# Two-layer graph network with neighbour aggregation, layer normalisation and spectral diffusion

A Trainium2 kernel in raw Bass, and a series of changes to it. Each change is traced through the code, then its result is given.

The list `ITEMS` fixes one order of work for all engines: "T" items build the first layer's aggregation, "A" items multiply a finished block into the spectral sums in `spec`, and "Z" items form the second layer's result. The sync queue loads 2048-column chunks into the eight slots of `raw`; ScalarE writes the high half of each split to `hi`, VectorE or GpSimd writes the remainder to `lo`, and TensorE adds three products of high and low parts in PSUM. Each "A" product lands in one of the two banks of `part`, and `add_part` on VectorE adds it to `spec`. On each engine the pattern `BODY` runs 14 times, in a loop except for the sync queue's first pass, followed by `LAST_BODY`, a tail and, on all but GpSimd, a final loop. Only semaphore counts such as `s_hi`, `s_lo`, `s_lo_pool`, `s_half`, `s_added` and `s_y` order the engines.

## The inputs

The reference program's inputs, by name, type and shape:

~~~text
x: float32 [8192, 128]
adj: float32 [8192, 8192]
L0_gnn_kernel: float32 [128, 128]
L0_gnn_bias: float32 [128]
L0_gnn_beta: float32 [8192]
L1_gnn_edge_index: int32 [2, 100]
L1_gnn_L: float32 [2, 2]
L1_gnn_mass: float32 [8192]
L1_gnn_evals0: float32 [64]
L1_gnn_evals1: float32 [128]
L1_gnn_diffusion_time: float32 [2, 128]
~~~

## The kernel

This version passes the check below.

~~~python
from contextlib import ExitStack
import concourse.bass as bass
from concourse import mybir
F32 = mybir.dt.float32
F32R = mybir.dt.float32r
ALU = mybir.AluOpType
ACT = mybir.ActivationFunctionType
AX = mybir.AxisListType
P = 128
N = 8192
F = 128
W = 512
TILES = N // P
BLOCKS = N // W
SUB = W // P
CHUNK = SUB * W
HALF = CHUNK // 2
RAW = 8
SPLIT = 4
LEAD = 3
HELD = 2
EPS = 1e-5
LATER = RAW - HELD - LEAD
BODY = [("A", c) for c in range(HELD)]
for i in range(BLOCKS - LEAD - HELD):
    BODY += [("A", HELD + i), ("T", LEAD + i)] if HELD + i < BLOCKS - LATER else [("T", LEAD + i)]
BODY += [("A", c) for c in range(BLOCKS - LEAD, BLOCKS - LATER)]
BODY += [("T", t) for t in range(BLOCKS - HELD, BLOCKS)]
BODY += [("A", BLOCKS - 3), ("T", 0), ("A", BLOCKS - 2), ("A", BLOCKS - 1)] + [("T", t) for t in range(1, LEAD)]
LAST_BODY = [("A", c) for c in range(HELD)]
for i in range(BLOCKS - LEAD - HELD):
    LAST_BODY += [None if i < LEAD else ("A", HELD + i - LEAD), ("T", LEAD + i)]
LAST_BODY += [("T", t) for t in range(BLOCKS - HELD, BLOCKS)]
LAST_BODY += [("A", c) for c in range(BLOCKS - (RAW - HELD), BLOCKS)]
assert BODY.index(("T", BLOCKS - HELD)) == LAST_BODY.index(("T", BLOCKS - HELD)) and len(LAST_BODY) == len(BODY)
L = len(BODY)
assert L == 2 * BLOCKS and BODY.index(("T", BLOCKS - HELD)) + RAW == L and L % RAW == 0
GAP_HEAD = RAW - HELD - LEAD
HEAD = BLOCKS + GAP_HEAD + LEAD
PASSES = BLOCKS - 2
LAST = HEAD + PASSES * L
TAIL = LAST + L
FINAL = TAIL + BLOCKS
ITEMS = [("T", t) for t in range(BLOCKS)] + [None] * GAP_HEAD + [("T", t) for t in range(LEAD)]
ITEMS += BODY * PASSES + LAST_BODY
ITEMS += [("A", c) for c in range(BLOCKS)] + [("Z", g) for g in range(BLOCKS * BLOCKS)]
def is_loaded(n):
    return ITEMS[n] is not None and not (ITEMS[n][0] == "A" and ITEMS[n][1] < HELD)
def is_turned(item):
    return item[0] == "T" and item[1] >= BLOCKS - HELD
LOADS = [sum(is_loaded(n) for n in range(at % RAW, at + 1, RAW)) for at in range(len(ITEMS))]
def running(marks):
    counts, count = [], 0
    for mark in marks:
        count += bool(mark)
        counts.append(count)
    return counts
STEPS = running(item is not None and item[0] == "T" and not is_turned(item) for item in ITEMS)
GPSIMD_LOW = {("A", c) for c in (1, 14, 15)}
BY_GPSIMD = [h == 1 and n < TAIL and ITEMS[n] in GPSIMD_LOW for n in range(len(ITEMS)) for h in range(2)]
LOW_GPSIMD = running(BY_GPSIMD)
LOW_VECTOR = running(ITEMS[u // 2] is not None and not BY_GPSIMD[u] for u in range(len(BY_GPSIMD)))
def missing_after(n):
    count = 0
    while n + 1 + count < len(ITEMS) and ITEMS[n + 1 + count] is None:
        count += 1
    return count
def build(nc, adj_t, adj_n, x_tiles, x_blocks, beta_mass, gnn_kernel, bias, evals0, evals1, times, x1_store, out):
    with ExitStack() as ctx:
        def sb(name, shape, dt=F32):
            return ctx.enter_context(nc.sbuf_tensor(name, shape, dt))
        def pb(name, shape):
            return ctx.enter_context(nc.psum_tensor(name, shape, F32))
        def sem(name):
            return ctx.enter_context(nc.semaphore(name))
        raw = sb("raw", [P, RAW, CHUNK])
        hi = sb("hi", [P, SPLIT, HALF], F32R)
        lo = sb("lo", [P, SPLIT, HALF], F32R)
        w_hi = sb("w_hi", [P, TILES * F], F32R)
        w_lo = sb("w_lo", [P, TILES * F], F32R)
        spec = sb("spec", [P, N])
        y_hi = sb("y_hi", [P, W], F32R)
        y_lo = sb("y_lo", [P, W], F32R)
        xi = sb("xi", [P, W])
        work = sb("work", [P, W])
        rows = sb("rows", [P, 2 * W])
        held_sums = sb("held_sums", [P, SUB, HELD])
        unused = sb("unused", [P, W], mybir.dt.bfloat16)
        k_sb = sb("k_sb", [P, F])
        bias_sb = sb("bias_sb", [P, F])
        ident = sb("ident", [P, P])
        ones = sb("ones", [P, 1])
        t_sb = sb("t_sb", [P, 2])
        bm = sb("bm", [P, 2 * SUB])
        e0 = xi[:, 0:TILES]
        e1 = xi[:, TILES:TILES + P]
        deg = sb("deg", [P, SUB])
        deg_held = sb("deg_held", [P, SUB])
        inv = sb("inv", [P, SUB])
        stats = sb("stats", [P, SUB, 6])
        mean = sb("mean", [P, SUB])
        gap = sb("gap", [P, SUB])
        var = sb("var", [P, SUB])
        root = sb("root", [P, SUB])
        quot = sb("quot", [P, SUB])
        rstd = sb("rstd", [P, SUB])
        shift = sb("shift", [P, SUB])
        res_t = spec[:, 0:2 * W].rearrange("p (b w) -> p b w", b=2)
        x1_in = spec[:, 2 * W:4 * W].rearrange("p (b w) -> p b w", b=2)
        fin = spec[:, 4 * W:6 * W].rearrange("p (b w) -> p b w", b=2)
        acc = pb("acc", [P, W])
        part = pb("part", [P, 2, W])
        turned = pb("turned", [P, 4, W])
        kout = pb("kout", [P, W])
        degp = turned[:, 3, 0:SUB]
        acc_end = [acc, kout]
        s_raw = [sem(f"s_raw{i}") for i in range(RAW)]
        s_hi = sem("s_hi")
        s_lo = sem("s_lo")
        s_lo_pool = sem("s_lo_pool")
        s_half = sem("s_half")
        s_rows = sem("s_rows")
        s_x = [sem(f"s_quarter{i}") for i in range(4)]
        s_whi = sem("s_whi")
        s_wlo = sem("s_wlo")
        s_zero = sem("s_zero")
        s_deg = sem("s_deg")
        s_share = sem("s_share")
        s_held = sem("s_held")
        s_xb = sem("s_xb")
        s_turn = sem("s_turn")
        s_evals = sem("s_evals")
        s_const = sem("s_const")
        s_ones = sem("s_ones")
        s_ident = sem("s_ident")
        s_negt = sem("s_negt")
        s_exp = sem("s_exp")
        s_xi = sem("s_xi")
        s_diag = sem("s_diag")
        s_agg = sem("s_agg")
        s_aggc = sem("s_aggc")
        s_kout = sem("s_kout")
        s_dve = sem("s_dve")
        s_var = sem("s_var")
        s_root = sem("s_root")
        s_y = sem("s_y")
        s_x1 = sem("s_x1")
        s_added = sem("s_added")
        s_norm = sem("s_norm")
        s_xn = sem("s_xn")
        s_yhi = sem("s_yhi")
        s_coef = sem("s_coef")
        s_zt = sem("s_zt")
        s_zhi = sem("s_zhi")
        s_zlo = sem("s_zlo")
        s_res = sem("s_res")
        s_rt = sem("s_rt")
        s_x1in = [sem("s_x1in0"), sem("s_x1in1")]
        s_sum = sem("s_sum")
        s_fin = sem("s_fin")
        s_out = sem("s_out")
        CONSTS = 3
        CHAIN = 11
        CHAIN_END = 8
        FEATURES_AT = BODY.index(("T", 0)) - 1
        CHAIN_AT = L - 4, L - 3, L - 2
        BIAS_AT = FEATURES_AT
        TURN_AT, SUM_AT, ROOT_AT, OUT_AT = 3, 6, 8, 11
        Z_TURN, Z_SPLIT = 11, 14
        out_blocks = out.rearrange("(b k p) f -> b p k f", k=SUB, p=P)
        block = ctx.enter_context(nc.Block())
        def landed(eng, q, m):
            per_pass = 0 if isinstance(m, int) else LOADS[q + L] - LOADS[q]
            eng.wait_ge(s_raw[q % RAW], m * (16 * per_pass) + 16 * LOADS[q])
        def halves(q, m, h):
            return m * (2 * L) + 2 * q + h + 1
        def turns(q, m, h):
            count = sum(item is not None and is_turned(item) for item in ITEMS[:q])
            return m * (2 * HELD) + 2 * count + h + 1
        def wait_low(eng, q, m, h):
            u = 2 * q + h
            done, counts = (s_lo_pool, LOW_GPSIMD) if BY_GPSIMD[u] else (s_lo, LOW_VECTOR)
            per_pass = 0 if isinstance(m, int) else counts[u + 2 * L] - counts[u]
            eng.wait_ge(done, m * per_pass + counts[u])
        def step_for(q, h):
            return 1 + (2 * missing_after(q) if h else 0)
        @block.sync
        def _(sp):
            def load(src, index, q, m):
                in_loop = not isinstance(m, int)
                before = (q + L if in_loop else q) - RAW
                while before >= 0 and ITEMS[before] is None:
                    before -= RAW
                if before >= 0:
                    u = 2 * before + 1
                    if ITEMS[before][0] == "T":
                        done, count, per_pass = s_rows, 2 * STEPS[before], 2 * (BLOCKS - HELD)
                    elif BY_GPSIMD[u]:
                        done, count, per_pass = s_lo_pool, LOW_GPSIMD[u], len(GPSIMD_LOW)
                    elif before < TAIL:
                        done, count, per_pass = s_lo, LOW_VECTOR[u], 2 * L - len(GPSIMD_LOW)
                    else:
                        done, count, per_pass = s_lo, LOW_VECTOR[u], 2 * L
                    sp.wait_ge(done, m * per_pass + count - per_pass if in_loop else count)
                sp.dma_start(raw[:, q % RAW, :], src[bass.ds(index, 1), :, :].rearrange("a p n -> p (a n)"))\
                  .then_inc(s_raw[q % RAW], 16)
            def load_step(t, block_at, q, m):
                if t < BLOCKS - HELD:
                    load(adj_t, block_at + t + HELD, q, m)
                else:
                    load(adj_n, block_at + t + HELD - BLOCKS, q, m)
            for n in range(HEAD):
                if n < 4:
                    quarter = slice(n * N // 4, (n + 1) * N // 4)
                    sp.dma_start(spec[:, quarter], x_tiles[:, quarter]).then_inc(s_x[n], 16)
                if ITEMS[n] is not None:
                    load_step(ITEMS[n][1], BLOCKS * (n >= BLOCKS), n, 0)
            def one_pass(order, q0, m, block_at):
                for q, item in enumerate(order):
                    if item is None:
                        continue
                    kind, t = item
                    if kind == "A":
                        if t >= HELD:
                            load(adj_n, block_at + t, q0 + q, m)
                    else:
                        load_step(t, block_at + (BLOCKS if t >= LEAD else 2 * BLOCKS), q0 + q, m)
            one_pass(BODY, HEAD, 0, 0)
            with sp.Fori(1, PASSES) as m:
                one_pass(BODY, HEAD, m, m * BLOCKS)
            one_pass(LAST_BODY, LAST, 0, PASSES * BLOCKS)
            for c in range(HELD, BLOCKS):
                load(adj_n, (BLOCKS - 1) * BLOCKS + c, TAIL + c, 0)
            def final(q0, m, first):
                for g in range(BLOCKS):
                    load(adj_t, m * (2 * BLOCKS) + first + g, q0 + g, m)
            final(FINAL, 0, 0)
            with sp.Fori(0, (BLOCKS - 2) // 2) as m:
                final(FINAL + BLOCKS, m, BLOCKS)
                final(FINAL + 2 * BLOCKS, m, 2 * BLOCKS)
            final(FINAL + (BLOCKS - 1) * BLOCKS, 0, (BLOCKS - 1) * BLOCKS)
            sp.wait_ge(s_out, 16 * BLOCKS)
            sp.wait_ge(s_x1, 16 * BLOCKS)
        @block.gpsimd
        def _(pool):
            nc.gpsimd.memset(ones[:, :], 1.0).then_inc(s_ones, 1)
            nc.gpsimd.memset(ident[:, :], 0.0).then_inc(s_ident, 1)
            pool.wait_ge(s_ident, 1)
            nc.gpsimd.affine_select(out=ident[:, :], in_=ident[:, :], compare_op=ALU.not_equal, fill=1.0,
                                    base=0, pattern=[[-1, P]], channel_multiplier=1).then_inc(s_ident, 1)
            def add_rows(t, q, m, s):
                landed(pool, q, m)
                before = m * (2 * (BLOCKS - HELD)) + 2 * (STEPS[q] - 1)
                head = isinstance(m, int) and m + s == 0
                first, second = raw[:, q % RAW, 0:HALF], raw[:, q % RAW, HALF:CHUNK]
                if t == 0:
                    if not head:
                        pool.wait_ge(s_deg, m + s)
                    wait_low(pool, q, m, 1)
                    nc.gpsimd.tensor_tensor(rows[:, :], first, second, ALU.add).then_inc(s_rows, 2)
                    return
                pool.wait_ge(s_rows, before)
                nc.gpsimd.tensor_tensor(rows[:, :], rows[:, :], first, ALU.add).then_inc(s_rows, 1)
                pool.wait_ge(s_rows, before + 1)
                wait_low(pool, q, m, 1)
                if head:
                    pool.wait_ge(s_share, t)
                    nc.gpsimd.tensor_tensor(rows[:, 0:W], rows[:, 0:W], second[:, 0:W], ALU.add).then_inc(s_rows, 1)
                else:
                    nc.gpsimd.tensor_tensor(rows[:, :], rows[:, :], second, ALU.add).then_inc(s_rows, 1)
            def low(q, m):
                pool.wait_ge(s_hi, halves(q, m, 1))
                wait_low(pool, q, m, 0)
                u = 2 * q + 1
                nc.gpsimd.tensor_tensor(lo[:, u % SPLIT, :], raw[:, q % RAW, HALF:CHUNK],
                                        hi[:, u % SPLIT, :].bitcast(F32), ALU.subtract).then_inc(s_lo_pool, 1)
            def add_bias(m, s):
                pool.wait_ge(s_agg, m + s + 1)
                nc.gpsimd.tensor_tensor(xi[:, :].rearrange("p (k f) -> p k f", f=F),
                                        xi[:, :].rearrange("p (k f) -> p k f", f=F),
                                        bias_sb[:, :].unsqueeze(1).to_broadcast([P, SUB, F]), ALU.add).then_inc(s_xb, 1)
            pool.wait_ge(s_const, 16 * CONSTS)
            for n in range(HEAD):
                if ITEMS[n] is not None and not is_turned(ITEMS[n]):
                    add_rows(ITEMS[n][1], n, 0, n // BLOCKS)
                if n == BLOCKS:
                    add_bias(0, 0)
            def one_pass(order, q0, m, s):
                for q, item in enumerate(order):
                    if item is not None and item[0] == "T" and not is_turned(item):
                        t = item[1]
                        add_rows(t, q0 + q, m, s + (0 if t >= LEAD else 1))
                    if item in GPSIMD_LOW:
                        low(q0 + q, m)
                    if q == BIAS_AT:
                        add_bias(m, s)
            with pool.Fori(0, PASSES) as m:
                one_pass(BODY, HEAD, m, 1)
            one_pass(LAST_BODY, LAST, 0, BLOCKS - 1)
            pool.wait_ge(s_exp, 2)
            pool.wait_ge(s_y, BLOCKS)
            for c in range(BLOCKS):
                if c:
                    pool.wait_ge(s_coef, 2 * c)
                nc.gpsimd.tensor_tensor(rows[:, 0:W].rearrange("p (k f) -> p k f", f=P),
                                        e1.unsqueeze(1).to_broadcast([P, SUB, P]),
                                        e0[:, c * SUB:(c + 1) * SUB].unsqueeze(2).to_broadcast([P, SUB, P]),
                                        ALU.mult).then_inc(s_coef, 1)
                pool.wait_ge(s_coef, 2 * c + 1)
                pool.wait_ge(s_added, (BLOCKS - 1) * BLOCKS + c + 2)
                nc.gpsimd.tensor_tensor(spec[:, c * W:(c + 1) * W], rows[:, 0:W], spec[:, c * W:(c + 1) * W],
                                        ALU.mult).then_inc(s_coef, 1)
        @block.scalar
        def _(act):
            act.dma_start(k_sb[:, :], gnn_kernel).then_inc(s_const, 16)
            act.dma_start(bias_sb[:, :], bias.partition_broadcast(P)).then_inc(s_const, 16)
            act.dma_start(t_sb[:, :], times).then_inc(s_const, 16)
            def split(q, m, item, between=None):
                turn = is_turned(item)
                if not turn:
                    landed(act, q, m)
                for h in range(2):
                    if not (isinstance(m, int) and 2 * q + h < SPLIT):
                        act.wait_ge(s_half, halves(q, m, h) - SPLIT)
                    if turn:
                        act.wait_ge(s_turn, turns(q, m, h))
                        src = turned[:, 2 * h:2 * h + 2, :].rearrange("p a w -> p (a w)")
                    else:
                        src = raw[:, q % RAW, h * HALF:(h + 1) * HALF]
                    nc.scalar.activation(hi[:, (2 * q + h) % SPLIT, :], src, ACT.Copy).then_inc(s_hi, step_for(q, h))
                    if h == 0 and between is not None:
                        between()
                    if sums:
                        held_row_sum(m, *sums.pop(0))
                if turn:
                    sums.extend((q, item[1] - BLOCKS + HELD, k) for k in range(SUB))
                    held_row_sum(m, *sums.pop(0))
            sums = []
            def held_row_sum(m, q, i, k):
                before = SUB * sum(item is not None and is_turned(item) for item in ITEMS[:q]) + k
                if before > 0:
                    act.wait_ge(s_held, m * (SUB * HELD) + before)
                nc.scalar.activation(unused[:, :], raw[:, q % RAW, k * W:(k + 1) * W], ACT.Copy,
                                     accum_out=held_sums[:, k, i:i + 1]).then_inc(s_held, 1)
            def load_block(m, s):
                if not (isinstance(m, int) and s + m == 0):
                    act.wait_ge(s_y, m + s)
                act.dma_start(xi[:, :], x_blocks[bass.ds(m + s, 1), :, :].rearrange("a p n -> p (a n)"))\
                   .then_inc(s_xi, 16)
                act.dma_start(bm[:, :], beta_mass[bass.ds(m + s, 1), :, :].rearrange("a p n -> p (a n)"))\
                   .then_inc(s_xi, 16)
            def diag(m, s):
                act.wait_ge(s_xi, m * 32 + 32 * (s + 1))
                if not (isinstance(m, int) and s + m == 0):
                    act.wait_ge(s_x1, m * 16 + 16 * s)
                for k in range(SUB):
                    nc.scalar.activation(work[:, k * P:(k + 1) * P], ident[:, :], ACT.Copy,
                                         scale=bm[:, k:k + 1]).then_inc(s_diag, 1)
            def copy_agg(m, s, bank):
                act.wait_ge(s_agg, m + s + 1)
                nc.scalar.activation(work[:, :], bank, ACT.Copy).then_inc(s_aggc, 1)
            def take_root(m, nth):
                act.wait_ge(s_var, m + nth + 1)
                nc.scalar.activation(root[:, :], var[:, :], ACT.Sqrt).then_inc(s_root, 1)
            def normalise(m, s):
                act.wait_ge(s_norm, m + s + 1)
                for k in range(SUB):
                    cols = slice(k * F, (k + 1) * F)
                    nc.scalar.activation(work[:, cols], work[:, cols], ACT.Identity, scale=rstd[:, k:k + 1],
                                         bias=shift[:, k:k + 1]).then_inc(s_xn, 1)
            def mass_high(m, s, last_a):
                act.wait_ge(s_xn, m * SUB + SUB * (s + 1))
                if last_a is not None:
                    act.wait_ge(s_half, last_a)
                for k in range(SUB):
                    cols = slice(k * F, (k + 1) * F)
                    nc.scalar.activation(y_hi[:, cols], work[:, cols], ACT.Copy, scale=bm[:, SUB + k:SUB + k + 1])\
                      .then_inc(s_yhi, 1)
            def store_x1(m, s):
                act.wait_ge(s_y, m + s + 1)
                act.dma_start(x1_store[bass.ds(m + s, 1), :, :].rearrange("a p n -> p (a n)"), work[:, :])\
                   .then_inc(s_x1, 16)
            load_block(0, 0)
            for n in range(HEAD):
                if n < 4:
                    quarter = slice(n * N // 4, (n + 1) * N // 4)
                    act.wait_ge(s_x[n], 16)
                    nc.scalar.activation(w_hi[:, quarter], spec[:, quarter], ACT.Copy).then_inc(s_whi, 1)
                if ITEMS[n] is not None:
                    split(n, 0, ITEMS[n])
                if 7 <= n < 7 + N // HALF:
                    if n == 7:
                        act.wait_ge(s_wlo, 4)
                    here = spec[:, (n - 7) * HALF:(n - 6) * HALF]
                    nc.scalar.activation(here, here, ACT.Copy, scale=0.0)\
                      .then_inc(s_zero if n < 6 + N // HALF else s_added, 1)
                if n == 4:
                    act.wait_ge(s_ident, 2)
                    diag(0, 0)
                if n == HEAD - 2:
                    copy_agg(0, 0, part[:, 0, :])
            while sums:
                held_row_sum(0, *sums.pop(0))
            take_root(0, 0)
            normalise(0, 0)
            mass_high(0, 0, None)
            def one_pass(order, q0, m, s):
                for q, item in enumerate(order):
                    between = None
                    if q == L - 1 and item == BODY[-1]:
                        between = lambda: mass_high(m, s + 1, halves(q0 + BODY.index(("A", BLOCKS - 1)), m, 1))
                    if item is not None:
                        split(q0 + q, m, item, between)
                    if q == 4:
                        store_x1(m, s)
                        load_block(m, s + 1)
                    if q == 10:
                        diag(m, s + 1)
                    if q == FEATURES_AT + 1:
                        copy_agg(m, s + 1, acc[:, :])
                    if q == L - 3:
                        take_root(m, s + 1)
                    if q == L - 2:
                        normalise(m, s + 1)
                if order is LAST_BODY:
                    mass_high(m, s + 1, halves(q0 + L - 1, m, 1))
                assert not sums
            with act.Fori(0, PASSES) as m:
                one_pass(BODY, HEAD, m, 0)
            one_pass(LAST_BODY, LAST, 0, PASSES)
            def split_z(c):
                act.wait_ge(s_zt, c + 1)
                nc.scalar.activation(w_hi[:, c * W:(c + 1) * W], turned[:, c % 4, :], ACT.Copy).then_inc(s_zhi, 1)
            for e in range(2 * BLOCKS):
                split(TAIL + e, 0, ITEMS[TAIL + e])
                if e == 0:
                    store_x1(0, BLOCKS - 1)
                    act.dma_start(e0, evals0.partition_broadcast(P)).then_inc(s_evals, 16)
                    act.dma_start(e1, evals1.partition_broadcast(P)).then_inc(s_evals, 16)
                if e == 1:
                    act.wait_ge(s_negt, 1)
                    act.wait_ge(s_evals, 32)
                    nc.scalar.activation(e0, e0, ACT.Exp, scale=t_sb[:, 0:1]).then_inc(s_exp, 1)
                    nc.scalar.activation(e1, e1, ACT.Exp, scale=t_sb[:, 1:2]).then_inc(s_exp, 1)
                if 0 <= e - Z_SPLIT < BLOCKS:
                    split_z(e - Z_SPLIT)
            def finish(g, m, j, b):
                if g == 0:
                    if j == 0:
                        act.wait_ge(s_zt, BLOCKS)
                        act.wait_ge(s_x1, 16 * BLOCKS)
                    act.dma_start(x1_in[:, b, :], x1_store[bass.ds(m * 2 + j, 1), :, :]
                                  .rearrange("a p n -> p (a n)")).then_inc(s_x1in[b], 16)
                if g == 1:
                    act.wait_ge(s_half, halves(FINAL + (j + 1) * BLOCKS - 1, m, 1))
                    nc.scalar.activation(res_t[:, b, :], acc_end[b][:, :], ACT.Copy).then_inc(s_res, 1)
                if g == ROOT_AT:
                    take_root(m * 2, BLOCKS + j)
                if g == OUT_AT:
                    act.wait_ge(s_fin, m * 2 + j + 1)
                    act.dma_start(out_blocks[bass.ds(m * 2 + j, 1), :, :, :].rearrange("a p k f -> (a p) k f"),
                                  fin[:, b, :].rearrange("p (k f) -> p k f", f=F)).then_inc(s_out, 16)
                if g == BLOCKS - 1:
                    act.wait_ge(s_out, m * 32 + 16 * (j + 1))
            def final(q0, m, j, b):
                for g in range(BLOCKS):
                    split(q0 + g, m, ("Z", g))
                    finish(g, m, j, b)
            with act.Fori(0, (BLOCKS - 2) // 2) as m:
                final(FINAL + BLOCKS, m, 0, 0)
                final(FINAL + 2 * BLOCKS, m, 1, 1)
            final(FINAL + (BLOCKS - 1) * BLOCKS, 0, BLOCKS - 2, 0)
            for g in range(BLOCKS):
                finish(g, 0, BLOCKS - 1, 1)
        @block.vector
        def _(dve):
            chain = [0]
            def link(ins, base):
                chain[0] += 1
                ins.then_inc(s_dve, 1)
                dve.wait_ge(s_dve, base + chain[0])
            def split(q, m, item, between=None):
                for h in range(2):
                    if h == 1 and between is not None:
                        between()
                    if BY_GPSIMD[2 * q + h]:
                        continue
                    dve.wait_ge(s_hi, halves(q, m, h))
                    if is_turned(item):
                        src = turned[:, 2 * h:2 * h + 2, :].rearrange("p a w -> p (a w)")
                    else:
                        src = raw[:, q % RAW, h * HALF:(h + 1) * HALF]
                    nc.vector.tensor_tensor(lo[:, (2 * q + h) % SPLIT, :], src,
                                            hi[:, (2 * q + h) % SPLIT, :].bitcast(F32), ALU.subtract)\
                      .then_inc(s_lo, 1)
            def add_part(m, s, c, q):
                dve.wait_ge(s_half, halves(q, m, 1))
                if True:
                    dve.wait_ge(s_added, m * BLOCKS + s * BLOCKS + c + 1)
                here = spec[:, (c % BLOCKS) * W:(c % BLOCKS + 1) * W]
                nc.vector.tensor_tensor(here, part[:, c % 2, :], here, ALU.add).then_inc(s_added, 1)
            def statistics(src, base):
                for k in range(SUB):
                    ins = nc.vector.bn_stats(stats[:, k, :], src[:, k * F:(k + 1) * F])
                link(ins, base)
                nc.vector.tensor_tensor(mean[:, :], stats[:, :, 1], stats[:, :, 4], ALU.add)
                nc.vector.tensor_tensor(gap[:, :], stats[:, :, 1], stats[:, :, 4], ALU.subtract)
                link(nc.vector.tensor_tensor(var[:, :], stats[:, :, 2], stats[:, :, 5], ALU.add), base)
                nc.vector.tensor_scalar(mean[:, :], mean[:, :], 0.5, None, ALU.mult)
                nc.vector.tensor_scalar(var[:, :], var[:, :], 1.0 / F, EPS, ALU.mult, ALU.add)
                link(nc.vector.scalar_tensor_tensor(out=quot[:, :], in0=gap[:, :], scalar=0.25, in1=gap[:, :],
                                                    op0=ALU.mult, op1=ALU.mult), base)
                nc.vector.tensor_tensor(var[:, :], var[:, :], quot[:, :], ALU.add).then_inc(s_var, 1)
            def reciprocal_root(m, nth, base):
                dve.wait_ge(s_root, m + nth + 1)
                link(nc.vector.reciprocal(rstd[:, :], root[:, :]), base)
                link(nc.vector.scalar_tensor_tensor(out=quot[:, :], in0=var[:, :], scalar=0.5, in1=rstd[:, :],
                                                    op0=ALU.mult, op1=ALU.mult), base)
                link(nc.vector.scalar_tensor_tensor(out=quot[:, :], in0=root[:, :], scalar=0.5, in1=quot[:, :],
                                                    op0=ALU.mult, op1=ALU.add), base)
                link(nc.vector.reciprocal(rstd[:, :], quot[:, :]), base)
            def centre(dst, src, k):
                return nc.vector.tensor_scalar(dst[:, k * F:(k + 1) * F], src[:, k * F:(k + 1) * F],
                                               mean[:, k:k + 1], rstd[:, k:k + 1], ALU.subtract, ALU.mult)
            def layer0(m, s):
                chain[0] = 0
                base = m * CHAIN + s * CHAIN
                dve.wait_ge(s_deg, m + s + 1)
                dve.wait_ge(s_xi, m * 32 + 32 * (s + 1))
                dve.wait_ge(s_held, m * (SUB * HELD) + SUB * HELD * (s + 1))
                nc.vector.tensor_reduce(deg_held[:, :], held_sums[:, :, :], AX.X, ALU.add)
                link(nc.vector.tensor_tensor(deg[:, :], degp, bm[:, 0:SUB], ALU.add), base)
                link(nc.vector.tensor_tensor(deg[:, :], deg[:, :], deg_held[:, :], ALU.add), base)
                link(nc.vector.reciprocal(inv[:, :], deg[:, :]), base)
            def layer0_sum(m, s):
                base = m * CHAIN + s * CHAIN
                dve.wait_ge(s_kout, m + s + 1)
                dve.wait_ge(s_xb, m + s + 1)
                for k in range(SUB):
                    cols = slice(k * F, (k + 1) * F)
                    ins = nc.vector.scalar_tensor_tensor(out=work[:, cols], in0=kout[:, cols], scalar=inv[:, k:k + 1],
                                                         in1=xi[:, cols], op0=ALU.mult, op1=ALU.add)
                link(ins, base)
                statistics(work, base)
            def layer0_normalise(m, s):
                base = m * CHAIN + s * CHAIN
                reciprocal_root(m, s, base)
                nc.vector.scalar_tensor_tensor(out=shift[:, :], in0=mean[:, :], scalar=-1.0, in1=rstd[:, :],
                                               op0=ALU.mult, op1=ALU.mult).then_inc(s_norm, 1)
            def layer0_mass(m, s):
                dve.wait_ge(s_yhi, m * SUB + SUB * (s + 1))
                for k in range(SUB):
                    cols = slice(k * F, (k + 1) * F)
                    ins = nc.vector.scalar_tensor_tensor(out=y_lo[:, cols], in0=work[:, cols],
                                                         scalar=bm[:, SUB + k:SUB + k + 1],
                                                         in1=y_hi[:, cols].bitcast(F32),
                                                         op0=ALU.mult, op1=ALU.subtract)
                ins.then_inc(s_y, 1)
                assert chain[0] == CHAIN
            LAYER0 = [layer0, layer0_sum, layer0_normalise, layer0_mass]
            dve.wait_ge(s_const, 16 * CONSTS)
            nc.vector.tensor_scalar(t_sb[:, :], t_sb[:, :], -1.0, None, ALU.mult).then_inc(s_negt, 1)
            for n in range(HEAD):
                if n < 4:
                    quarter = slice(n * N // 4, (n + 1) * N // 4)
                    dve.wait_ge(s_whi, n + 1)
                    nc.vector.tensor_tensor(w_lo[:, quarter], spec[:, quarter], w_hi[:, quarter].bitcast(F32),
                                            ALU.subtract).then_inc(s_wlo, 1)
                if ITEMS[n] is not None:
                    split(n, 0, ITEMS[n])
                if 1 <= n < BLOCKS - HELD:
                    tile = raw[:, n % RAW, (SUB - 1) * W:SUB * W]
                    if n == 1:
                        nc.vector.tensor_copy(kout[:, :], tile).then_inc(s_share, 1)
                    else:
                        dve.wait_ge(s_share, n - 1)
                        nc.vector.tensor_tensor(kout[:, :], kout[:, :], tile, ALU.add).then_inc(s_share, 1)
                if n == BLOCKS - 1:
                    dve.wait_ge(s_rows, 2 * (BLOCKS - HELD))
                    dve.wait_ge(s_share, BLOCKS - HELD - 1)
                    nc.vector.tensor_tensor(rows[:, W:2 * W], rows[:, W:2 * W], kout[:, :], ALU.add)\
                      .then_inc(s_share, 1)
            for part_of in LAYER0:
                part_of(0, 0)
            dve.wait_ge(s_zero, N // HALF - 1)
            def one_pass(order, q0, m, s):
                for q, item in enumerate(order):
                    if q in CHAIN_AT:
                        LAYER0[CHAIN_AT.index(q)](m, s + 1)
                    between = None
                    if q == L - 1 and item == BODY[-1]:
                        between = lambda: layer0_mass(m, s + 1)
                    if item is not None:
                        split(q0 + q, m, item, between)
                    if q >= 2 and order[q - 2] is not None and order[q - 2][0] == "A":
                        add_part(m, s, order[q - 2][1], q0 + q - 2)
                for q in range(len(order) - 2, len(order)):
                    if order[q][0] == "A":
                        add_part(m, s, order[q][1], q0 + q)
                if order is LAST_BODY:
                    layer0_mass(m, s + 1)
            with dve.Fori(0, PASSES) as m:
                one_pass(BODY, HEAD, m, 0)
            one_pass(LAST_BODY, LAST, 0, PASSES)
            for e in range(2 * BLOCKS):
                split(TAIL + e, 0, ITEMS[TAIL + e])
                if 0 <= e - 2 < BLOCKS:
                    add_part(0, BLOCKS - 1, e - 2, TAIL + e - 2)
                if 0 <= e - Z_SPLIT < BLOCKS:
                    c = e - Z_SPLIT
                    dve.wait_ge(s_zhi, c + 1)
                    nc.vector.tensor_tensor(w_lo[:, c * W:(c + 1) * W], turned[:, c % 4, :],
                                            w_hi[:, c * W:(c + 1) * W].bitcast(F32), ALU.subtract).then_inc(s_zlo, 1)
            def finish(g, m, j, b):
                base = BLOCKS * CHAIN + m * (2 * CHAIN_END) + j * CHAIN_END
                if g == SUM_AT:
                    chain[0] = 0
                    dve.wait_ge(s_rt, m * 2 + j + 1)
                    dve.wait_ge(s_x1in[b], m * 16 + 16 * (j // 2 + 1))
                    link(nc.vector.tensor_tensor(x1_in[:, b, :], turned[:, 2 + b, :], x1_in[:, b, :], ALU.add), base)
                    statistics(x1_in[:, b, :], base)
                if g == ROOT_AT:
                    reciprocal_root(m * 2, BLOCKS + j, base)
                    for k in range(SUB):
                        ins = centre(fin[:, b, :], x1_in[:, b, :], k)
                    ins.then_inc(s_fin, 1)
                    assert chain[0] == CHAIN_END
            def final(q0, m, j, b):
                for g in range(BLOCKS):
                    split(q0 + g, m, ("Z", g))
                    finish(g, m, j, b)
            with dve.Fori(0, (BLOCKS - 2) // 2) as m:
                final(FINAL + BLOCKS, m, 0, 0)
                final(FINAL + 2 * BLOCKS, m, 1, 1)
            final(FINAL + (BLOCKS - 1) * BLOCKS, 0, BLOCKS - 2, 0)
            for g in range(BLOCKS):
                finish(g, 0, BLOCKS - 1, 1)
        @block.tensor
        def _(pe):
            def multiply(dst, left_hi, left_lo, first_tile, q, m, start, stop, ahead=None, between=None):
                for h in range(2):
                    at = (2 * q + h) % SPLIT
                    pe.wait_ge(s_hi, halves(q, m, h))
                    for k in range(2):
                        cols = slice((first_tile + 2 * h + k) * P, (first_tile + 2 * h + k + 1) * P)
                        moving = hi[:, at, k * W:(k + 1) * W]
                        nc.tensor.matmul(dst, left_hi[:, cols], moving, start=(start and h == 0 and k == 0), stop=False)
                        nc.tensor.matmul(dst, left_lo[:, cols], moving, start=False, stop=False)
                    wait_low(pe, q, m, h)
                    for k in range(2):
                        cols = slice((first_tile + 2 * h + k) * P, (first_tile + 2 * h + k + 1) * P)
                        ins = nc.tensor.matmul(dst, left_hi[:, cols], lo[:, at, k * W:(k + 1) * W],
                                               start=False, stop=(stop and h == 1 and k == 1))
                    ins.then_inc(s_half, step_for(q, h))
                    if ahead is not None and is_turned(ahead):
                        turn_half(ahead, q + 2, m, h)
                    if between is not None and h == 0:
                        between()
            def turn_half(item, q, m, h):
                landed(pe, q, m)
                if item[1] > BLOCKS - HELD:
                    wait_low(pe, q - 1, m, h)
                for k in range(2):
                    for b in range(SUB):
                        at = b * W + (2 * h + k) * P
                        turn = nc.tensor.transpose(turned[:, 2 * h + k, b * P:(b + 1) * P],
                                                   raw[:, q % RAW, at:at + P], ident[:, :])
                turn.then_inc(s_turn, 1)
            def first_product(t, q, m, s, bank, ahead=None):
                if t == 0 and not (isinstance(m, int) and m + s < 2):
                    pe.wait_ge(s_aggc, m + s)
                multiply(bank, w_hi, w_lo, SUB * ((t + HELD) % BLOCKS), q, m, t == 0, False, ahead)
                if t == BLOCKS - 1:
                    pe.wait_ge(s_diag, m * SUB + SUB * (s + 1))
                    for k in range(SUB):
                        cols = slice(k * P, (k + 1) * P)
                        ins = nc.tensor.matmul(bank[:, cols], xi[:, cols], work[:, cols],
                                               start=False, stop=(k == SUB - 1))
                    ins.then_inc(s_agg, 1)
                    degree_product(m, s)
            def degree_product(m, s):
                pe.wait_ge(s_rows, m * (2 * (BLOCKS - HELD)) + 2 * (BLOCKS - HELD) * (s + 1))
                if isinstance(m, int) and m + s == 0:
                    pe.wait_ge(s_share, BLOCKS - HELD)
                for k in range(SUB):
                    for a in range(2):
                        ins = nc.tensor.matmul(turned[:, 3, k:k + 1], rows[:, a * W + k * P:a * W + (k + 1) * P],
                                               ones[:, :], start=(a == 0), stop=(a == 1))
                ins.then_inc(s_deg, 1)
            def feature_product(m, s):
                pe.wait_ge(s_aggc, m + s + 1)
                for k in range(SUB):
                    cols = slice(k * P, (k + 1) * P)
                    ins = nc.tensor.matmul(kout[:, k * F:(k + 1) * F], work[:, cols], k_sb[:, :], start=True, stop=True)
                ins.then_inc(s_kout, 1)
            def second_product(c, q, m, s, ahead=None, between=None):
                if c == 0:
                    pe.wait_ge(s_y, m + s + 1)
                if c >= 1:
                    pe.wait_ge(s_added, m * BLOCKS + s * BLOCKS + c)
                multiply(part[:, c % 2, :], y_hi, y_lo, 0, q, m, True, True, ahead, between)
            pe.wait_ge(s_const, 16 * CONSTS)
            pe.wait_ge(s_ones, 1)
            pe.wait_ge(s_ident, 2)
            for n in range(HEAD):
                if ITEMS[n] is None:
                    continue
                t = ITEMS[n][1]
                if n < BLOCKS:
                    pe.wait_ge(s_wlo, max(u + HELD for u in range(n + 1) if u < BLOCKS - HELD) // 4 + 1)
                    first_product(t, n, 0, 0, part[:, 0, :], ITEMS[n + 2] if n + 2 < BLOCKS else None)
                else:
                    first_product(t, n, 0, 1, acc[:, :])
                    if t == 0:
                        feature_product(0, 0)
            def one_pass(order, q0, m, s):
                for q, item in enumerate(order):
                    kind, t = item or (None, None)
                    ahead = order[q + 2] if q + 2 < len(order) else None
                    if item is None:
                        pass
                    elif kind == "A":
                        between = (lambda: feature_product(m, s + 1)) if q == FEATURES_AT else None
                        second_product(t, q0 + q, m, s, ahead, between)
                    elif t >= LEAD:
                        first_product(t, q0 + q, m, s + 1, acc[:, :], ahead)
                    else:
                        first_product(t, q0 + q, m, s + 2, acc[:, :], ahead)
            with pe.Fori(0, PASSES) as m:
                one_pass(BODY, HEAD, m, 0)
            one_pass(LAST_BODY, LAST, 0, PASSES)
            for e in range(2 * BLOCKS):
                if e < BLOCKS:
                    second_product(e, TAIL + e, 0, BLOCKS - 1)
                else:
                    pe.wait_ge(s_zlo, e - BLOCKS + 1)
                    multiply(acc[:, :], w_hi, w_lo, SUB * (e - BLOCKS), TAIL + e, 0,
                             e == BLOCKS, e == 2 * BLOCKS - 1)
                c = e - Z_TURN
                if 0 <= c < BLOCKS:
                    pe.wait_ge(s_coef, 2 * (c + 1))
                    if c >= 4:
                        pe.wait_ge(s_zlo, c - 3)
                    for k in range(SUB):
                        at = c * W + k * P
                        turn = nc.tensor.transpose(turned[:, c % 4, k * P:(k + 1) * P], spec[:, at:at + P], ident[:, :])
                    turn.then_inc(s_zt, 1)
            def finish(g, m, j, b):
                if g == TURN_AT:
                    pe.wait_ge(s_res, m * 2 + j + 1)
                    for k in range(SUB):
                        cols = slice(k * P, (k + 1) * P)
                        turn = nc.tensor.transpose(turned[:, 2 + b, cols], res_t[:, b, cols], ident[:, :])
                    turn.then_inc(s_rt, 1)
            def final(q0, m, j, b):
                for g in range(BLOCKS):
                    multiply(acc_end[1 - b][:, :], w_hi, w_lo, SUB * g, q0 + g, m, g == 0, g == BLOCKS - 1)
                    finish(g, m, j, b)
            with pe.Fori(0, (BLOCKS - 2) // 2) as m:
                final(FINAL + BLOCKS, m, 0, 0)
                final(FINAL + 2 * BLOCKS, m, 1, 1)
            final(FINAL + (BLOCKS - 1) * BLOCKS, 0, BLOCKS - 2, 0)
            finish(TURN_AT, 0, BLOCKS - 1, 1)
def kernel(**inputs):
    import numpy as np
    import concourse.bacc as bacc
    from concourse.bass_utils import run_bass_kernel_spmd
    adj = np.asarray(inputs["adj"])
    x = np.asarray(inputs["x"])
    beta_mass = np.stack([np.asarray(inputs["L0_gnn_beta"]), np.asarray(inputs["L1_gnn_mass"])])
    arrays = {
        "adj_t": adj.reshape(BLOCKS, W, BLOCKS, SUB, P).transpose(0, 2, 4, 3, 1).reshape(-1, P, CHUNK),
        "adj_n": adj.reshape(BLOCKS, SUB, P, BLOCKS, W).transpose(0, 3, 2, 1, 4).reshape(-1, P, CHUNK),
        "x_tiles": x.reshape(TILES, P, F).transpose(1, 0, 2).reshape(P, TILES * F),
        "x_blocks": x.reshape(BLOCKS, SUB, P, F).transpose(0, 2, 1, 3).reshape(BLOCKS, P, SUB * F),
        "beta_mass": beta_mass.reshape(2, BLOCKS, SUB, P).transpose(1, 3, 0, 2).reshape(BLOCKS, P, 2 * SUB),
        "gnn_kernel": np.asarray(inputs["L0_gnn_kernel"]),
        "bias": np.asarray(inputs["L0_gnn_bias"]),
        "evals0": np.asarray(inputs["L1_gnn_evals0"]),
        "evals1": np.asarray(inputs["L1_gnn_evals1"]),
        "times": np.asarray(inputs["L1_gnn_diffusion_time"]).T,
    }
    arrays = {name: np.ascontiguousarray(a) for name, a in arrays.items()}
    nc = bacc.Bacc("TRN2", target_bir_lowering=False, num_devices=1)
    args = [nc.dram_tensor(name, a.shape, F32, kind="ExternalInput").ap() for name, a in arrays.items()]
    args.append(nc.dram_tensor("x1_store", (BLOCKS, P, SUB * F), F32).ap())
    args.append(nc.dram_tensor("out", (N, F), F32, kind="ExternalOutput").ap())
    build(nc, *args)
    result = run_bass_kernel_spmd(nc, [arrays], core_ids=[0])
    return result.results[0]["out"]
~~~

## The check

Each version is built for the chip and then run in the instruction-level simulator with its race detector on. The run must end, and the outputs must be finite and agree with the reference within bounds. A version can fail by a data race (a PSUM bank conflict among them), a semaphore race, a deadlock, NaN or inf, wrong values, a read of memory that it has not written, or a refusal by the build. The simulator fills memory that was never written with NaN and refuses most reads of bytes that still belong to an earlier tile.

## Change 1, to the kernel above

~~~diff
--- before.py
+++ after.py
@@ -26,7 +26,7 @@
     BODY += [("A", HELD + i), ("T", LEAD + i)] if HELD + i < BLOCKS - LATER else [("T", LEAD + i)]
 BODY += [("A", c) for c in range(BLOCKS - LEAD, BLOCKS - LATER)]
 BODY += [("T", t) for t in range(BLOCKS - HELD, BLOCKS)]
-BODY += [("A", BLOCKS - 3), ("T", 0), ("A", BLOCKS - 2), ("A", BLOCKS - 1)] + [("T", t) for t in range(1, LEAD)]
+BODY += [("A", BLOCKS - 3), ("T", 0), ("T", 1), ("A", BLOCKS - 2), ("A", BLOCKS - 1), ("T", 2)]
 LAST_BODY = [("A", c) for c in range(HELD)]
 for i in range(BLOCKS - LEAD - HELD):
     LAST_BODY += [None if i < LEAD else ("A", HELD + i - LEAD), ("T", LEAD + i)]
@@ -56,7 +56,7 @@
         counts.append(count)
     return counts
 STEPS = running(item is not None and item[0] == "T" and not is_turned(item) for item in ITEMS)
-GPSIMD_LOW = {("A", c) for c in (1, 14, 15)}
+GPSIMD_LOW = {("A", c) for c in (1, 15)}
 BY_GPSIMD = [h == 1 and n < TAIL and ITEMS[n] in GPSIMD_LOW for n in range(len(ITEMS)) for h in range(2)]
 LOW_GPSIMD = running(BY_GPSIMD)
 LOW_VECTOR = running(ITEMS[u // 2] is not None and not BY_GPSIMD[u] for u in range(len(BY_GPSIMD)))
~~~

The change moves ("T", 1) ahead of ("A", 14) and ("A", 15) at the end of BODY and takes ("A", 14) out of GPSIMD_LOW. Two things are to be checked: whether the waits on s_lo and s_lo_pool still count the low halves each engine writes, and whether add_part reads part[:, 0, :] for block 14 before the next pass's second_product overwrites it.

One pass of `BODY` has 32 items and 64 low halves. `GPSIMD_LOW` names ("A", 1) and ("A", 15), one half each. `low` runs `if item in GPSIMD_LOW`, and the vector split skips by `BY_GPSIMD`, built from the same set for items before `TAIL`. That makes 2 increments of `s_lo_pool` and 62 of `s_lo` per pass, the strides that `wait_low` and `load` use. The counts agree.

("A", 14) now stands at position 29, ("A", 15) at 30 and ("T", 2) at 31. So `add_part` for block 14 comes at q = 31, after `split`. Between the halves of that same split, `between` calls `layer0_mass`, which ends in `ins.then_inc(s_y, 1)`.

In the next pass `second_product` with c == 0 waits for `s_y`, then for `s_hi`; the `s_added` wait is under `if c >= 1`. The last vector work TensorE has awaited is the second low half of ("T", 2), issued just before that `add_part`. TensorE can therefore write `part[:, 0, :]` while VectorE reads it, which the Trainium skill's page "PSUM — Partial Sum Buffer" gives as a bank collision.

Verdict: it fails with a data race.

Result: the version failed with a data race.

~~~text
PsumBankConflict: PSUM bank conflict (core 0): PE WRITE(part) and the earlier DVE READ(part) both use PSUM bank 1, partitions 0-31, and nothing orders them: the earlier instruction is DVE instruction #190 and engine PE is only synchronized with DVE instructions through #189. Two engines may not access one 2048-byte PSUM bank within the same 32-partition quadrant at the same time, reads included and whether or not their bytes overlap (here partitions 0-127 on DVE and 0-127 on PE): the bank is one single-ported RAM per partition and the hardware does not arbitrate. On trn2 the NEFF runs to completion and NRT reports TRAINIUM_NC_ERROR_TYPE_PSUM_COLLISION (NRT_EXEC_COMPLETED_WITH_ERR, code 1004), a colliding read can return corrupted data and a colliding Activation or DVE write is mostly dropped; measured for every pairing of a PE write, an Activation read or write and a DVE read or write in one block, clean across quadrants and across banks. Order the two with a semaphore wait, or put them on different banks. (neuron-cc's scheduler fences such pairs, in a pass concourse does not run; Tile serializes the accesses to each PSUM bank.)
[cut]
~~~

## Change 2, to the kernel above

~~~diff
--- before.py
+++ after.py
@@ -26,7 +26,7 @@
     BODY += [("A", HELD + i), ("T", LEAD + i)] if HELD + i < BLOCKS - LATER else [("T", LEAD + i)]
 BODY += [("A", c) for c in range(BLOCKS - LEAD, BLOCKS - LATER)]
 BODY += [("T", t) for t in range(BLOCKS - HELD, BLOCKS)]
-BODY += [("A", BLOCKS - 3), ("T", 0), ("A", BLOCKS - 2), ("A", BLOCKS - 1)] + [("T", t) for t in range(1, LEAD)]
+BODY += [("A", BLOCKS - 3), ("T", 0), ("T", 1), ("A", BLOCKS - 2), ("A", BLOCKS - 1), ("T", 2)]
 LAST_BODY = [("A", c) for c in range(HELD)]
 for i in range(BLOCKS - LEAD - HELD):
     LAST_BODY += [None if i < LEAD else ("A", HELD + i - LEAD), ("T", LEAD + i)]
@@ -56,7 +56,7 @@
         counts.append(count)
     return counts
 STEPS = running(item is not None and item[0] == "T" and not is_turned(item) for item in ITEMS)
-GPSIMD_LOW = {("A", c) for c in (1, 14, 15)}
+GPSIMD_LOW = {("A", c) for c in (1, 2, 14, 15)}
 BY_GPSIMD = [h == 1 and n < TAIL and ITEMS[n] in GPSIMD_LOW for n in range(len(ITEMS)) for h in range(2)]
 LOW_GPSIMD = running(BY_GPSIMD)
 LOW_VECTOR = running(ITEMS[u // 2] is not None and not BY_GPSIMD[u] for u in range(len(BY_GPSIMD)))
~~~

The change moves ("T", 1) ahead of ("A", 14) and ("A", 15) at the end of BODY and adds ("A", 2) to GPSIMD_LOW. Two things are to be checked: whether every add_part read of part[:, c % 2, :] precedes the matmul that next starts in that bank, across passes included, and whether load waits on the right s_lo or s_lo_pool count before refilling raw.

`part` has two banks, and block c uses bank c % 2. `s_added` starts at 1, so the wait for 16p + c in `second_product` means that block c - 2 of pass p has been read; for c = 1 it means block 15 of the pass before. For c = 0 there is only `pe.wait_ge(s_y, m + s + 1)`, which must stand for the read of block 14.

With ("T", 1) moved, ("A", 14) is at 29, so its `add_part` is issued at q = 31 after `split` returns. `s_y` rises inside that split, through `between`, ahead of the second low half of ("T", 2). TensorE's waits reach that low half and no further, so ("A", 0) of the next pass can start in `part[:, 0, :]` during the read of block 14.

For `raw`, a pass has 4 GpSimd halves and 60 vector halves. ("A", 2) at position 2 is the pool's increment 4p + 2, and `load` for position 10 waits for that count on `s_lo_pool`, with `len(GPSIMD_LOW)` as stride. The refills are ordered; the bank of block 14 is not.

Verdict: it fails with a data race.

Result: the version failed with a data race.

~~~text
PsumBankConflict: PSUM bank conflict (core 0): PE WRITE(part) and the earlier DVE READ(part) both use PSUM bank 1, partitions 0-31, and nothing orders them: the earlier instruction is DVE instruction #188 and engine PE is only synchronized with DVE instructions through #187. Two engines may not access one 2048-byte PSUM bank within the same 32-partition quadrant at the same time, reads included and whether or not their bytes overlap (here partitions 0-127 on DVE and 0-127 on PE): the bank is one single-ported RAM per partition and the hardware does not arbitrate. On trn2 the NEFF runs to completion and NRT reports TRAINIUM_NC_ERROR_TYPE_PSUM_COLLISION (NRT_EXEC_COMPLETED_WITH_ERR, code 1004), a colliding read can return corrupted data and a colliding Activation or DVE write is mostly dropped; measured for every pairing of a PE write, an Activation read or write and a DVE read or write in one block, clean across quadrants and across banks. Order the two with a semaphore wait, or put them on different banks. (neuron-cc's scheduler fences such pairs, in a pass concourse does not run; Tile serializes the accesses to each PSUM bank.)
[cut]
~~~

## Change 3, to the kernel above

~~~diff
--- before.py
+++ after.py
@@ -56,7 +56,7 @@
         counts.append(count)
     return counts
 STEPS = running(item is not None and item[0] == "T" and not is_turned(item) for item in ITEMS)
-GPSIMD_LOW = {("A", c) for c in (1, 14, 15)}
+GPSIMD_LOW = {("A", c) for c in (13, 14, 15)}
 BY_GPSIMD = [h == 1 and n < TAIL and ITEMS[n] in GPSIMD_LOW for n in range(len(ITEMS)) for h in range(2)]
 LOW_GPSIMD = running(BY_GPSIMD)
 LOW_VECTOR = running(ITEMS[u // 2] is not None and not BY_GPSIMD[u] for u in range(len(BY_GPSIMD)))
~~~

The change gives the second low half of ("A", 13) to GpSimd and returns that of ("A", 1) to the vector engine. Two things are to be checked: whether low for ("A", 13), issued just before add_bias in the loop, and feature_product can all proceed without a circular wait, and whether s_lo and s_lo_pool counts still match in BODY and LAST_BODY for wait_low and load.

In `BODY` ("A", 13) is at position 26, which is also `FEATURES_AT` and `BIAS_AT`. GpSimd's `low` there waits for `s_hi` of the second half, which ScalarE writes once TensorE has released item 24, and for VectorE's first low half. `add_bias` then waits for `s_agg`, raised by TensorE at ("T", 15), position 25. TensorE runs the first half of 26, then `feature_product` waits for `s_aggc` from `copy_agg`. ScalarE issues that after its split of 27, which waits for `s_half` only through item 25. None of these needs TensorE's second half of 26, the one that waits for `low`, so no circle closes.

Each pass has 3 pool halves, at 26, 28 and 29 in `BODY` and at 29, 30 and 31 in `LAST_BODY`. The strides in `load` are 3 and 64 - 3 = 61. The slot of ("A", 13) is refilled at position 2 of pass m after `s_lo_pool` reaches 3(m - 1) + 1, exactly its increment. In `LAST_BODY` its count is 14 · 3 + 1 = 43, awaited at `TAIL` + 5. ("A", 1) is now awaited through `s_lo`, where VectorE increments it.

Verdict: it passes the check.

Result: the version passed the check.
